# Rebalancing the last normalisation rows across engines and reordering the round-1 recurrence and FFN work

A Trainium2 kernel in raw Bass, reviewed for correctness before it was run.

## The reference

~~~python
import numpy as np
import jax
import jax.numpy as jnp
def _softmax(x, axis=-1):
    return jax.nn.softmax(x, axis=axis)
def _gelu(x):
    return jax.nn.gelu(x, approximate=True)
def _silu(x):
    return jax.nn.silu(x)
def _sigmoid(x):
    return jax.nn.sigmoid(x)
def _layernorm(x, axis=-1, eps=1e-05):
    m = jnp.mean(x, axis=axis, keepdims=True)
    v = jnp.var(x, axis=axis, keepdims=True)
    return (x - m) / jnp.sqrt(v + eps)
def _scatter_add(tgt, idx, src, axis=0):
    return tgt.at[idx].add(src)
def _segment_sum(src, seg, n):
    return jax.ops.segment_sum(src, seg, n)
kernel_name = 'mk_seq_postln_d1_jaxref_r4_e7b352'
def setup_inputs(seed: int=0):
    np.random.seed(seed)
    _w = jnp.asarray
    def _L0_attn_setup():
        import jax, jax.numpy as jnp
        import numpy as np
        import math
        B, T, C = (64, 128, 256)
        LAYER_ID, N_LAYER = (6, 12)
        def _wkv(w, u, k, v):
            b, t, c = k.shape
            def step(carry, kv):
                aa, bb, pp = carry
                kt, vt = kv
                ww = u + kt
                q = jnp.maximum(pp, ww)
                e1 = jnp.exp(pp - q)
                e2 = jnp.exp(ww - q)
                y = (e1 * aa + e2 * vt) / (e1 * bb + e2)
                ww2 = pp + w
                q2 = jnp.maximum(ww2, kt)
                e1 = jnp.exp(ww2 - q2)
                e2 = jnp.exp(kt - q2)
                return ((e1 * aa + e2 * vt, e1 * bb + e2, q2), y)
            init = (jnp.zeros((b, c), k.dtype), jnp.zeros((b, c), k.dtype), jnp.full((b, c), -1e+38, k.dtype))
            _, ys = jax.lax.scan(step, init, (jnp.swapaxes(k, 0, 1), jnp.swapaxes(v, 0, 1)))
            return jnp.swapaxes(ys, 0, 1)
        key = jax.random.key(seed)
        k1, k2, k3, k4, k5 = jax.random.split(key, 5)
        r01 = LAYER_ID / N_LAYER
        r10 = 1.0 - r01
        i = jnp.arange(C, dtype=jnp.float32)
        ddd = i / C
        time_decay = -5.0 + 8.0 * (i / (C - 1)) ** (0.7 + 1.3 * r01)
        zigzag = ((jnp.arange(C) + 1) % 3 - 1).astype(jnp.float32) * 0.5
        time_first = jnp.full((C,), math.log(0.3), jnp.float32) + zigzag
        time_mix_k = (ddd ** r10).reshape(1, 1, C)
        time_mix_v = (ddd ** r10 + 0.3 * r01).reshape(1, 1, C)
        time_mix_r = (ddd ** (0.5 * r10)).reshape(1, 1, C)
        x = jax.random.normal(k1, (B, T, C), jnp.float32)
        Wk = jax.random.normal(k2, (C, C), jnp.float32) * 0.02
        Wv = jax.random.normal(k3, (C, C), jnp.float32) * 0.02
        Wr = jax.random.normal(k4, (C, C), jnp.float32) * 0.02
        Wo = jax.random.normal(k5, (C, C), jnp.float32) * 0.02
        return {'x': x, 'time_decay': time_decay, 'time_first': time_first, 'time_mix_k': time_mix_k, 'time_mix_v': time_mix_v, 'time_mix_r': time_mix_r, 'Wk': Wk, 'Wv': Wv, 'Wr': Wr, 'Wo': Wo}
    _L0_attn_in = _L0_attn_setup()
    def _L0_ffn_setup():
        import jax, jax.numpy as jnp
        import numpy as np
        DIM = 256
        HIDDEN = 768
        SCALE = 1.0 / 127.0
        def _dequant(w_int, dtype):
            return w_int.astype(dtype) * jnp.asarray(SCALE, dtype)
        key = jax.random.key(seed)
        k_x, k_g, k_u, k_d = jax.random.split(key, 4)
        x = jax.random.normal(k_x, (4, 512, DIM), dtype=jnp.float32)
        w_gate = jax.random.randint(k_g, (HIDDEN, DIM), -127, 128, dtype=jnp.int32)
        w_up = jax.random.randint(k_u, (HIDDEN, DIM), -127, 128, dtype=jnp.int32)
        w_down = jax.random.randint(k_d, (DIM, HIDDEN), -127, 128, dtype=jnp.int32)
        return {'x': x, 'w_gate': w_gate, 'w_up': w_up, 'w_down': w_down}
    _L0_ffn_in = _L0_ffn_setup()
    _d = {'L0_attn_x': _L0_attn_in['x'], 'L0_attn_time_decay': _L0_attn_in['time_decay'], 'L0_attn_time_first': _L0_attn_in['time_first'], 'L0_attn_time_mix_k': _L0_attn_in['time_mix_k'], 'L0_attn_time_mix_v': _L0_attn_in['time_mix_v'], 'L0_attn_time_mix_r': _L0_attn_in['time_mix_r'], 'L0_attn_Wk': _L0_attn_in['Wk'], 'L0_attn_Wv': _L0_attn_in['Wv'], 'L0_attn_Wr': _L0_attn_in['Wr'], 'L0_attn_Wo': _L0_attn_in['Wo'], 'L0_ffn_w_gate': _L0_ffn_in['w_gate'], 'L0_ffn_w_up': _L0_ffn_in['w_up'], 'L0_ffn_w_down': _L0_ffn_in['w_down']}
    _x0 = _d['L0_attn_x']
    _d['L0_attn_x'] = jax.random.normal(jax.random.fold_in(jax.random.key(seed), 1), (1, 4096, 256), dtype=_x0.dtype)
    del _x0
    return _d
def reference(L0_attn_x, L0_attn_time_decay, L0_attn_time_first, L0_attn_time_mix_k, L0_attn_time_mix_v, L0_attn_time_mix_r, L0_attn_Wk, L0_attn_Wv, L0_attn_Wr, L0_attn_Wo, L0_ffn_w_gate, L0_ffn_w_up, L0_ffn_w_down):
    def _L0_attn_ref(x, time_decay, time_first, time_mix_k, time_mix_v, time_mix_r, Wk, Wv, Wr, Wo):
        import jax, jax.numpy as jnp
        import numpy as np
        import math
        B, T, C = (64, 128, 256)
        LAYER_ID, N_LAYER = (6, 12)
        def _wkv(w, u, k, v):
            b, t, c = k.shape
            def step(carry, kv):
                aa, bb, pp = carry
                kt, vt = kv
                ww = u + kt
                q = jnp.maximum(pp, ww)
                e1 = jnp.exp(pp - q)
                e2 = jnp.exp(ww - q)
                y = (e1 * aa + e2 * vt) / (e1 * bb + e2)
                ww2 = pp + w
                q2 = jnp.maximum(ww2, kt)
                e1 = jnp.exp(ww2 - q2)
                e2 = jnp.exp(kt - q2)
                return ((e1 * aa + e2 * vt, e1 * bb + e2, q2), y)
            init = (jnp.zeros((b, c), k.dtype), jnp.zeros((b, c), k.dtype), jnp.full((b, c), -1e+38, k.dtype))
            _, ys = jax.lax.scan(step, init, (jnp.swapaxes(k, 0, 1), jnp.swapaxes(v, 0, 1)))
            return jnp.swapaxes(ys, 0, 1)
        xx = jnp.pad(x, ((0, 0), (1, 0), (0, 0)))[:, :-1]
        xk = x * time_mix_k + xx * (1.0 - time_mix_k)
        xv = x * time_mix_v + xx * (1.0 - time_mix_v)
        xr = x * time_mix_r + xx * (1.0 - time_mix_r)
        k = jnp.einsum('btc,dc->btd', xk, Wk)
        v = jnp.einsum('btc,dc->btd', xv, Wv)
        sr = jax.nn.sigmoid(jnp.einsum('btc,dc->btd', xr, Wr))
        w = -jnp.exp(time_decay)
        rwkv = sr * _wkv(w, time_first, k, v)
        return jnp.einsum('btc,dc->btd', rwkv, Wo)
    def _L0_ffn_ref(x, w_gate, w_up, w_down):
        import jax, jax.numpy as jnp
        import numpy as np
        DIM = 256
        HIDDEN = 768
        SCALE = 1.0 / 127.0
        def _dequant(w_int, dtype):
            return w_int.astype(dtype) * jnp.asarray(SCALE, dtype)
        wg = _dequant(w_gate, x.dtype)
        wu = _dequant(w_up, x.dtype)
        wd = _dequant(w_down, x.dtype)
        gate = jnp.einsum('bsd,hd->bsh', x, wg)
        up = jnp.einsum('bsd,hd->bsh', x, wu)
        h = jax.nn.silu(gate) * up
        return jnp.einsum('bsh,dh->bsd', h, wd)
    x = L0_attn_x
    x = _layernorm(x + _L0_attn_ref(x, L0_attn_time_decay, L0_attn_time_first, L0_attn_time_mix_k, L0_attn_time_mix_v, L0_attn_time_mix_r, L0_attn_Wk, L0_attn_Wv, L0_attn_Wr, L0_attn_Wo), axis=-1)
    x = _layernorm(x + _L0_ffn_ref(x, L0_ffn_w_gate, L0_ffn_w_up, L0_ffn_w_down), axis=-1)
    return x
_drawn_inputs = setup_inputs
def setup_inputs(seed=0):
    import zlib
    import numpy as np
    out = dict(_drawn_inputs(seed))
    spreads = {}
    factors = {'L0_attn_time_first': 8.0,
     'L0_attn_time_mix_k': 8.0,
     'L0_attn_time_mix_v': 5.546,
     'L0_attn_time_mix_r': 8.0,
     'L0_attn_Wk': 8.0,
     'L0_attn_Wr': 8.0}
    for name, (base, spread) in spreads.items():
        noise = np.random.default_rng([zlib.crc32(name.encode()), seed]).standard_normal(out[name].shape)
        drawn = base * np.exp(spread * noise) if base else spread * noise
        out[name] = jnp.asarray(drawn.astype(out[name].dtype))
    for name, factor in factors.items():
        out[name] = (out[name] * factor).astype(out[name].dtype)
    return out
~~~

## The kernel before

This version passed the check below.

Parts that the change does not touch are left out, as marked.

~~~python
import concourse.bass as bass
from concourse import mybir
from contextlib import ExitStack
def rwkv_swiglu_kernel(nc: bass.Bass, xT: bass.AP, x: bass.AP, params: bass.AP, wk: bass.AP, wv: bass.AP,
                       wr: bass.AP, wo: bass.AP, wg: bass.AP, wu: bass.AP, wd: bass.AP, out: bass.AP):
    f32 = mybir.dt.float32
    f32r = mybir.dt.float32r
    i32 = mybir.dt.int32
    ALU = mybir.AluOpType
    ACT = mybir.ActivationFunctionType
    P = 128
    T, C = x.shape
    H = wd.shape[0]
    N = 512
    NC = T // N + 1
    CH = C // P
    NT = N // P
    NM = H // P
    NP = NM - 2
    NH = 3
    SCALE = 1.0 / 127.0
    EPS = 1e-5
    EXACT = 4096.0
    START = -1e38
    DECAY, FIRST, MIX = 0, 1, 2
    K, V, R = range(3)
    IN_NEW, IN_OLD, OUT = range(3)
    NW = 3
    CAP = 30.0
# ... lines 30 to 33 left out
    with ctx:
        def sb(name, shape, dt=f32):
            return ctx.enter_context(nc.sbuf_tensor(name, shape, dt))
        def ps(name, shape):
            return ctx.enter_context(nc.psum_tensor(name, shape, f32))
        def sem(name):
            return ctx.enter_context(nc.semaphore(name))
# ... lines 41 to 196 left out
        stats2_ready = sem("stats2_ready")
        mv2_ready = sem("mv2_ready")
        lnv2_ready = sem("lnv2_ready")
        rstd2_ready = sem("rstd2_ready")
        shift2_ready = sem("shift2_ready")
        y_ready = sem("y_ready")
        stored_tail = sem("stored_tail")
        y_upper_ready = sem("y_upper_ready")
        hhi_last_ready = sem("hhi_last_ready")
        y_last_ready = sem("y_last_ready")
        block = ctx.enter_context(nc.Block())
        def first(c):
            return isinstance(c, int) and c == 0
        def last(c):
            return isinstance(c, int) and c == NC - 1
        def steps(c):
            return N // 2 if isinstance(c, int) and c in (0, NC - 1) else N
        def start(c):
            return 0 if first(c) else c * N - N // 2
        def xt_of(c):
            return xt2 if isinstance(c, int) and c == 2 else xt
        def x1_of(c):
            return x1_last if last(c) else x1
        def gate_bank(c):
            return bank_c if last(c) else bank_a
        def up_bank(c):
            return bank_d if last(c) else bank_b
        def halved(c):
            return N // steps(c)
        def lows_ahead(c):
            return c * NP if first(c) else c * NP + (NM - NP)
        def place(c, i):
            return (1, 0, 2)[i] if isinstance(c, int) and c == 2 else i
        @block.sync
        def _(sp):
            def rows(c):
                return bass.ds(0 if first(c) else c * NT - NT // 2, steps(c) // P)
            def load_xt(c):
                if isinstance(c, int) and c == 3:
                    sp.wait_ge(last_steps_done, 1)
                    sp.wait_ge(r1_mixed, CH)
                elif not (isinstance(c, int) and c < 3):
                    sp.wait_ge(mixed, (c - 2) * (3 * CH))
                sp.dma_start(xt_of(c)[:, :, 0:steps(c) + 1],
                             xT_v[:, :, bass.ds(start(c), steps(c) + 1)]).then_inc(xt2_in if isinstance(c, int) and c == 2
                                                                                     else xt_in, 16)
            def load_xrow(c):
                if not first(c):
                    sp.wait_ge(res1_ready, c * 2)
                sp.dma_start(xrow[:, 0:steps(c) // P, :],
                             x_v[:, rows(c), :]).then_inc(xrow_in, 16)
            def store(c):
                sp.wait_ge(y_ready, c * NT + NT)
                sp.dma_start(out_v[:, rows(c), :], y[:, 0:steps(c) // P, :]).then_inc(stored, 16)
            def store_lower():
                c = NC - 2
                sp.wait_ge(y_ready, c * NT + 2)
                sp.dma_start(out_v[:, bass.ds(c * NT - NT // 2, 2), :], y[:, 0:2, :]).then_inc(stored_tail, 16)
            def store_upper():
                c = NC - 2
                sp.wait_ge(y_ready, c * NT + 3)
                sp.wait_ge(y_upper_ready, 1)
                sp.dma_start(out_v[:, bass.ds(c * NT - NT // 2 + 2, 2), :], y[:, 2:4, :]).then_inc(stored_tail, 16)
            def store_last(q):
                c = NC - 1
                sp.wait_ge(y_last_ready, q + 1)
                sp.dma_start(out_v[:, bass.ds(c * NT - NT // 2 + q, 1), :], y_last[:, q:q + 1, :]).then_inc(stored_tail, 16)
            sp.dma_start(xt0[:, 0, :], xT_v[:, 0, 0:steps(0) + 1]).then_inc(xt00_in, 16)
            sp.dma_start(xt0[:, 1, :], xT_v[:, 1, 0:steps(0) + 1]).then_inc(xt01_in, 16)
            sp.dma_start(wkT[:, 1, :], wk[P:2 * P, :]).then_inc(wk1_in, 16)
            load_xt(1)
            sp.dma_start(wg_i[:, :, :], wg.rearrange("(h p) n -> p h n", p=P)).then_inc(wg_in, 16)
            sp.dma_start(wu_i[:, :, :], wu.rearrange("(h p) n -> p h n", p=P)).then_inc(wu_in, 16)
            sp.dma_start(wd_i[:, :, :], wd.rearrange("(m p) c -> p m c", p=P)).then_inc(wd_in, 16)
            sp.dma_start(woT[:, :, :], wo.rearrange("(h p) d -> p h d", p=P)).then_inc(wo_in, 16)
            load_xrow(0)
            load_xt(2)
            load_xrow(1)
            load_xt(3)
            load_xrow(2)
            load_xt(4)
            def store_and_loads(j):
                store(j - 2)
                load_xrow(j + 1)
                load_xt(j + 3)
            store_and_loads(2)
            with sp.Fori(3, NC - 4) as j:
                store_and_loads(j)
            store_and_loads(NC - 4)
            store(NC - 5)
            load_xrow(NC - 2)
            store(NC - 4)
            load_xrow(NC - 1)
            store(NC - 3)
            store_lower()
            store_upper()
            store_last(0)
            store_last(1)
            sp.wait_ge(stored, 16 * (NC - 2))
            sp.wait_ge(stored_tail, 4 * 16)
        @block.gpsimd
        def _(pool):
            def diff(c, h):
                if h == 0:
                    if c == 2:
                        pool.wait_ge(xt2_in, 16)
                    else:
                        pool.wait_ge(xt_in, (c if c < 2 else c - 1) * 16)
                n = steps(c)
                nc.gpsimd.tensor_tensor(dx[:, h, 0:n], xt_of(c)[:, h, 1:n + 1], xt_of(c)[:, h, 0:n],
                                        ALU.subtract).then_inc(dx_ready, 1)
            def mixing(c, s, i, h, count=1):
                pool.wait_ge(dx_scaled, (c - 1) * (3 * CH) + (place(c, i) * CH + h + 1))
                n = steps(c)
                nc.gpsimd.tensor_tensor(mix[:, s, i, h, 0:n], mix[:, s, i, h, 0:n], xt_of(c)[:, h, 0:n],
                                        ALU.add).then_inc(mixed, count)
            def den_sum(c, h):
                pool.wait_ge(bb_ready, c * CH + (h + 1))
                pool.wait_ge(wts_ready, c * (NW * CH) + (NW * h + NW))
                pool.wait_ge(rwkv_ready, c)
                n = steps(c)
                nc.gpsimd.tensor_tensor(den[:, h, 0:n], wts[:, OUT, h, 0:n], state[:, 1, h, 0:n],
                                        ALU.add).then_inc(den_ready, 1)
            def out_arg(c, h):
                pool.wait_ge(gap_ready, c * CH + (h + 1))
                n = steps(c)
                nc.gpsimd.tensor_scalar(wts[:, OUT, h, 0:n], gap[:, h, 0:n], par[:, FIRST, h:h + 1], CAP, ALU.add,
                                        ALU.min).then_inc(out_arg_ready, 1)
            def carry_max(c):
                pool.wait_ge(gap_ready, (c - 1) * CH + CH)
                n = steps(c - 1)
                nc.gpsimd.tensor_copy(pmax[:, :, 0:1], pmax[:, :, n:n + 1]).then_inc(pmax_carried, 1)
            def carry_state(c):
                pool.wait_ge(num_ready_dve, c)
                n = steps(c - 1)
                nc.gpsimd.tensor_copy(state[:, :, :, 0:1], state[:, :, :, n:n + 1]).then_inc(state_carried, 1)
            def norm2_upper(q):
                pool.wait_ge(rstd2_ready, NC - 1)
                pool.wait_ge(stored, (NC - 2) * 16)
                nc.gpsimd.tensor_scalar(y[:, q, :], res2[:, q, :], mv2[:, q, 0:1], rstd2[:, q:q + 1],
                                        ALU.subtract, ALU.mult).then_inc(y_upper_ready, 1)
            def low_part(c, m):
                pool.wait_ge(hhi_ready, c * NM + (m + 1))
                if not first(c):
                    pool.wait_ge(ffn_ready, c * 2)
                n = steps(c)
                nc.gpsimd.tensor_tensor(hlo[:, m, 0:n], hid[:, m % NH, 0:n], hhi[:, m, 0:n].bitcast(f32),
                                        ALU.subtract).then_inc(hlo_ready, 1)
            def mix_chunk(c, s, which=range(3)):
                for i in which:
                    for h in range(CH):
                        mixing(c, s, i, h)
            def diffs(c):
                for h in range(CH):
                    diff(c, h)
            def round_(j, s, ffn, ahead):
                if not last(j) and j > 1:
                    den_sum(j, 0)
                    den_sum(j, 1)
                if ffn:
                    for m in range(NM if j == 1 else NP):
                        low_part(j - 1, m)
                        if j == 1 and m == 1:
                            mixing(2, 0, V, 1)
                            den_sum(1, 0)
                        if j == 1 and m == 2:
                            den_sum(1, 1)
                if not last(j):
                    carry_state(j + 1)
                if ahead:
                    if j == 1:
                        pool.wait_ge(dx_scaled, 2 * (3 * CH))
                        pool.wait_ge(k2_mixed, CH)
                        diffs(3)
                    pool.wait_ge(rwkv_ready, j + 1)
                    if j == 1:
                        mixing(2, 0, R, 0)
                        mixing(2, 0, R, 1, CH + 1)
                    else:
                        diffs(j + 2)
                    mix_chunk(j + 2, s, [K, V] if j == 1 else range(3))
                if not last(j):
                    out_arg(j + 1, 0)
                    out_arg(j + 1, 1)
                    if not last(j + 1):
                        carry_max(j + 2)
                if j == 1:
                    mix_chunk(3, s, [R])
            nc.gpsimd.memset(ident[:, :], 0.0).then_inc(ident_zero, 1)
            pool.wait_ge(ident_zero, 1)
            nc.gpsimd.affine_select(out=ident[:, :], in_=ident[:, :], compare_op=ALU.not_equal, fill=1.0, base=0,
                                    pattern=[[-1, P]], channel_multiplier=1).then_inc(ident_ready, 1)
            for h in range(CH):
                pool.wait_ge(r0_scaled, h + 1)
                nc.gpsimd.tensor_tensor(mix0[:, R, h, :], mix0[:, R, h, :], xt0[:, h, 0:steps(0)],
                                        ALU.add).then_inc(r0_mixed, 1)
            pool.wait_ge(par_in, 16)
            out_arg(0, 0)
            diffs(1)
            out_arg(0, 1)
            carry_max(1)
            pool.wait_ge(rwkv_ready, 1)
            for w_out, w_int, w_in, w_ready in ((wg_r, wg_i, wg_in, wg_ready), (wu_r, wu_i, wu_in, wu_ready),
                                                (wd_r, wd_i, wd_in, wd_ready)):
                pool.wait_ge(w_in, 16)
                nc.gpsimd.tensor_copy(w_out[:, :, :], w_int[:, :, :]).then_inc(w_ready, 1)
            carry_state(1)
            out_arg(1, 0)
            out_arg(1, 1)
            carry_max(2)
            pool.wait_ge(dx_scaled, 3 * CH)
            for h in range(CH):
                pool.wait_ge(r1_mixed, h + 1)
                diff(2, h)
            mixing(2, 0, V, 0)
            pool.wait_ge(wide_ready, 1)
            any_wide = pool.value_load(wide[0:1, 0:1], min_val=0, max_val=1)
            with pool.If(any_wide == 1):
                pool.wait_ge(squares_ready, 6)
                pool.wait_ge(wg_ready, 1)
                pool.wait_ge(wu_ready, 1)
                for w_int, w_f32 in ((wg_i, wg_f), (wu_i, wu_f), (wd_i, wd_f)):
                    nc.gpsimd.tensor_copy(w_f32, w_int[:, :, :]).then_inc(ffn_w_f32_ready, 1)
# ... lines 420 to 429 left out
        def _(sc):
# ... lines 431 to 438 left out
            def scale_dx(c, s, i, h, count=1):
                sc.wait_ge(dx_ready, (c - 1) * CH + (h + 1))
                if not (isinstance(c, int) and c < 3):
                    sc.wait_ge([k_ready, v_ready, r_ready][i], (c - 1) * CH)
                n = steps(c)
# ... lines 444 to 449 left out
            def norm1(c):
                if last(c):
                    return
                sc.wait_ge(shift1_ready, c + 1)
                sc.wait_ge(x1T_ready, c * CH)
                sc.wait_ge(res2_ready, c * 2)
                for q in range(steps(c) // P):
                    nc.scalar.activation(x1_of(c)[:, q, :], res1[:, q, :], ACT.Identity, bias=shift1[:, q:q + 1],
                                         scale=rstd1[:, q:q + 1]).then_inc(x1_ready, halved(c))
            def norm2(c, rows):
                if 0 in rows:
                    sc.wait_ge(shift2_ready, c + 1)
# ... lines 462 to 464 left out
                    if not first(c):
                        sc.wait_ge(stored, c * 16)
                for q in rows:
                    nc.scalar.activation(y[:, q, :], res2[:, q, :], ACT.Identity, bias=shift2[:, q:q + 1],
                                         scale=rstd2[:, q:q + 1]).then_inc(y_ready, halved(c))
            def log_den(c):
                sc.wait_ge(den_ready, c * CH + CH)
                n = steps(c)
                nc.scalar.activation(den[:, :, 0:n], den[:, :, 0:n], ACT.Ln, scale=2.0).then_inc(ln_ready, 1)
# ... lines 474 to 501 left out
            def silu(c, m):
# ... lines 503 to 506 left out
                nc.scalar.activation(act[:, m % 2, 0:n], gate_bank(c)[:, m % 2, 0:n], ACT.Silu,
                                     scale=SCALE).then_inc(act_ready, 1)
            def hid_high(c, m):
                sc.wait_ge(hid_ready, c * NM + (m + 1))
                if not first(c):
# ... lines 512 to 514 left out
            def round_(j, s, ahead, nxt):
                sc.preload_act_table_set("silu_and_others")
                row_at = {1: 0, 2: 1, 3: 2, 4: 3} if not (isinstance(j, int) and j < 2) else {}
                for m in range(NM):
                    silu(j - 1, m)
                    if m == 0 and not (isinstance(j, int) and j == 1):
                        receptance(j)
                    if m == 1 and isinstance(j, int) and j == 1:
                        scale_dx(2, 0, V, 1)
                    if m == 3:
                        hid_high(j - 1, m - 1)
                    if m in row_at and row_at[m] < steps(j - 2) // P:
                        norm2(j - 2, [row_at[m]])
                    if m not in (0, 3) and not (last(j) and m == NM - 1):
                        hid_high(j - 1, m - 1)
                    if m == 2 and isinstance(j, int) and j == 1:
                        receptance(j)
                sc.preload_act_table_set("natural_log_exp_and_others")
                log_den(j)
                if not last(j):
                    hid_high(j - 1, NM - 1)
                reciprocal(j)
                if last(j):
                    hid_high(j - 1, NM - 2)
                    hid_high(j - 1, NM - 1)
                if isinstance(j, int) and j == 1:
                    scale_dx(2, 0, R, 0, CH + 1)
                    scale_dx(2, 0, R, 1)
                if ahead:
                    scale_chunk(j + 2, s)
                first_norm(j, nxt)
            def first_norm(j, nxt):
                if last(j):
                    for q in range(steps(j) // P):
                        rstd_row(j, q, mv1, lnv1, rstd1, mv1_ready, lnv1_ready, rstd1_ready)
                else:
                    rstd(j, mv1, lnv1, rstd1, mv1_ready, lnv1_ready, rstd1_ready)
                norm1(j)
                if not first(j) and not last(j):
                    rstd(j - 1, mv2, lnv2, rstd2, mv2_ready, lnv2_ready, rstd2_ready)
                if nxt:
                    weights(j + 1, 0, range(2))
# ... lines 557 to 561 left out
            def range_check(n, i):
# ... lines 563 to 566 left out
                w_half = w_int[:, i * half:(i + 1) * half, :].rearrange("p a b -> p (a b)")
                nc.scalar.activation(res2[:, :, :].rearrange("p a b -> p (a b)")[:, 0:H], w_half, ACT.Square,
                                     scale=1.0 / EXACT,
                                     accum_out=squares[:, 2 * n + i:2 * n + i + 1]).then_inc(squares_ready, 1)
# ... lines 571 to 599 left out
            range_check(2, 0)
            range_check(2, 1)
            first_norm(0, True)
            scale_dx(2, 0, V, 0)
            round_(1, 1, True, True)
            round_(2, 0, True, True)
            with sc.Fori(3, NC - 2, 2) as j:
                round_(j, 1, True, True)
                round_(j + 1, 0, True, True)
            round_(NC - 2, 1, False, True)
            round_(NC - 1, 0, False, False)
            sc.preload_act_table_set("silu_and_others")
            for m in range(NM):
                silu(NC - 1, m)
                if m > 0:
                    hid_high(NC - 1, m - 1)
            sc.preload_act_table_set("natural_log_exp_and_others")
            rstd(NC - 2, mv2, lnv2, rstd2, mv2_ready, lnv2_ready, rstd2_ready)
            norm2(NC - 2, range(3))
            rstd_row(NC - 1, 0, mv2_last, lnv2_last, rstd2_last, mv2_ready, lnv2_ready, rstd2_ready)
            rstd_row(NC - 1, 1, mv2_last, lnv2_last, rstd2_last, mv2_ready, lnv2_ready, rstd2_ready)
        @block.vector
        def _(dve):
            def running_max(c, h):
                dve.wait_ge(k_ready, c * CH + (h + 1))
                if not first(c):
                    dve.wait_ge(pmax_carried, c)
                n = steps(c)
                nc.vector.tensor_tensor_scan(pmax[:, h, 1:n + 1], neg_decay[:, h:h + 1].broadcast_to([P, n]),
                                             bank_a[:, h, 0:n], pmax[:, h, 0:1], ALU.add,
                                             ALU.max).then_inc(pmax_ready, 1)
            def gaps(c, h):
                dve.wait_ge(pmax_ready, c * CH + (h + 1))
                n = steps(c)
                nc.vector.tensor_tensor(gap[:, h, 0:n], bank_a[:, h, 0:n], pmax[:, h, 0:n],
                                        ALU.subtract).then_inc(gap_ready, 1)
            def exp_args(c, h, which=(IN_NEW, IN_OLD)):
                dve.wait_ge(gap_ready, c * CH + (h + 1))
# ... lines 638 to 643 left out
            def scan_bb(c, h):
# ... lines 645 to 648 left out
                nc.vector.tensor_tensor_scan(state[:, 1, h, 1:n + 1], wts[:, IN_OLD, h, 0:n], wts[:, IN_NEW, h, 0:n],
                                             state[:, 1, h, 0:1], ALU.mult, ALU.add).then_inc(bb_ready, 1)
            def new_kv(c, h):
                dve.wait_ge(v_ready, c * CH + (h + 1))
                n = steps(c)
                nc.vector.tensor_tensor(kv[:, h, 0:n], wts[:, IN_NEW, h, 0:n], bank_d[:, h, 0:n],
                                        ALU.mult).then_inc(kv_ready, 1)
            def scan_aa(c, h):
                dve.wait_ge(kv_ready, c * CH + (h + 1))
                n = steps(c)
                nc.vector.tensor_tensor_scan(state[:, 0, h, 1:n + 1], wts[:, IN_OLD, h, 0:n], kv[:, h, 0:n],
                                             state[:, 0, h, 0:1], ALU.mult, ALU.add).then_inc(aa_ready, 1)
            def den_sum(c):
                dve.wait_ge(bb_ready, c * CH + CH)
                dve.wait_ge(wts_ready, c * (NW * CH) + NW * CH)
# ... lines 664 to 666 left out
                nc.vector.tensor_tensor(den[:, :, 0:n], wts[:, OUT, :, 0:n], state[:, 1, :, 0:n],
                                        ALU.add).then_inc(den_ready, CH)
            def num_new(c):
                dve.wait_ge(wts_ready, c * (NW * CH) + NW * CH)
# ... lines 671 to 673 left out
                nc.vector.tensor_tensor(num[:, :, 0:n], wts[:, OUT, :, 0:n], bank_d[:, :, 0:n],
                                        ALU.mult).then_inc(num_parts, 1)
            def numerator(c):
                dve.wait_ge(num_parts, c + 1)
# ... lines 678 to 681 left out
            def gate_num(c):
# ... lines 683 to 685 left out
                nc.vector.scalar_tensor_tensor(out=num[:, :, 0:n], in0=recv[:, :, 0:n], scalar=1.0, in1=num[:, :, 0:n],
                                               op0=ALU.add, op1=ALU.mult).then_inc(gated, 1)
            def divide(c):
                dve.wait_ge(gated, c + 1)
# ... lines 690 to 693 left out
                nc.vector.tensor_tensor(rwkv[:, :, 0:n], num[:, :, 0:n], den[:, :, 0:n],
                                        ALU.mult).then_inc(rwkv_ready, 1)
            def row_stats(c, res, stats, res_ready, stats_ready, tiles=None):
                for q in tiles or range(steps(c) // P):
                    if q % 2 == 0:
                        dve.wait_ge(res_ready, c * 2 + halved(c) * (q // 2 + 1))
                    nc.vector.bn_stats(stats[:, q, :], res[:, q, :]).then_inc(stats_ready, halved(c))
            def mean_var(c, stats, mv, mv_ready):
                for q in range(steps(c) // P):
                    nc.vector.bn_aggr(mv[:, q, :], stats[:, q, :]).then_inc(mv_ready, halved(c))
# ... lines 704 to 715 left out
            def residual2_row(c, q):
                dve.wait_ge(ffn_ready, c * 2 + q + 1)
                nc.vector.scalar_tensor_tensor(out=res2_last[:, q, :], in0=ffn[:, 2 * q, :], scalar=SCALE * SCALE,
                                               in1=x1_last[:, q, :], op0=ALU.mult, op1=ALU.add).then_inc(res2_ready, 1)
            def stats_row(c, q, res, stats, mv, res_ready, stats_ready, mv_ready):
                dve.wait_ge(res_ready, c * 2 + q + 1)
# ... lines 722 to 724 left out
            def norm_row(c, q, out, res, mv, rs, rstd_ready, ready, count):
                dve.wait_ge(rstd_ready, c + q + 1)
                nc.vector.tensor_scalar(out[:, q, :], res[:, q, :], mv[:, q, 0:1], rs[:, q:q + 1],
                                        ALU.subtract, ALU.mult).then_inc(ready, count)
            def norm_rows(c, out, res, mv, rs, rstd_ready, ready, count):
                dve.wait_ge(rstd_ready, c + 1)
                for q in range(steps(c) // P):
                    nc.vector.tensor_scalar(out[:, q, :], res[:, q, :], mv[:, q, 0:1], rs[:, q:q + 1],
                                            ALU.subtract, ALU.mult).then_inc(ready, count)
            def shift_rows1(c):
                dve.wait_ge(rstd1_ready, c + 1)
                nt = steps(c) // P
                nc.vector.scalar_tensor_tensor(out=shift1[:, 0:nt], in0=mv1[:, 0:nt, 0], scalar=-1.0, in1=rstd1[:, 0:nt],
                                               op0=ALU.mult, op1=ALU.mult).then_inc(shift1_ready, 1)
            def x1_low(c, h):
                dve.wait_ge(x1hi_ready, c * CH + (h + 1))
# ... lines 741 to 743 left out
                nc.vector.tensor_tensor(x1lo[:, h, 0:n], bank_b[:, h, 0:n], x1hi[:, h, 0:n].bitcast(f32),
                                        ALU.subtract).then_inc(x1lo_ready, 1)
            def product(c, m):
                dve.wait_ge(act_ready, c * NM + (m + 1))
                dve.wait_ge(up_ready, c * NM + (m + 1))
                if m >= NH:
                    dve.wait_ge(hlo_ready, lows_ahead(c) + (m - NH + 1))
                elif c == 1 or (m < NH - (NM - NP) and not first(c)):
                    dve.wait_ge(hlo_ready, lows_ahead(c - 1) + (m + NM - NH + 1))
                n = steps(c)
                nc.vector.tensor_tensor(hid[:, m % NH, 0:n], up_bank(c)[:, m % 2, 0:n], act[:, m % 2, 0:n],
                                        ALU.mult).then_inc(hid_ready, 1)
            def low_part(c, m):
                dve.wait_ge(hhi_ready, c * NM + (m + 1))
                if not first(c):
                    dve.wait_ge(ffn_ready, c * 2)
                n = steps(c)
                nc.vector.tensor_tensor(hlo[:, m, 0:n], hid[:, m % NH, 0:n], hhi[:, m, 0:n].bitcast(f32),
                                        ALU.subtract).then_inc(hlo_last_ready, 1)
            def split_last():
                c = NC - 1
                m = NM - 1
                n = steps(c)
                dve.wait_ge(hid_ready, c * NM + NM)
                dve.wait_ge(ffn_ready, c * 2)
                nc.vector.tensor_copy(hhi[:, m, 0:n], hid[:, m % NH, 0:n]).then_inc(hhi_last_ready, 1)
                dve.wait_ge(hhi_last_ready, 1)
                nc.vector.tensor_tensor(hlo[:, m, 0:n], hid[:, m % NH, 0:n], hhi[:, m, 0:n].bitcast(f32),
                                        ALU.subtract).then_inc(hlo_last_ready, 1)
            def residual2(c, banks=range(2)):
                if not first(c) and not last(c):
                    dve.wait_ge(y_ready, c * NT)
                for b in banks:
                    dve.wait_ge(ffn_ready, c * 2 + halved(c) * (b + 1))
                    nc.vector.scalar_tensor_tensor(out=(res2_last if last(c) else res2)[:, 2 * b:2 * b + 2, :], in0=ffn[:, 2 * b:2 * b + 2, :],
                                                   scalar=SCALE * SCALE, in1=x1_of(c)[:, 2 * b:2 * b + 2, :],
                                                   op0=ALU.mult, op1=ALU.add).then_inc(res2_ready, halved(c))
            def shift_rows2(c):
                dve.wait_ge(rstd2_ready, c + 1)
                nt = steps(c) // P
                nc.vector.scalar_tensor_tensor(out=shift2[:, 0:nt], in0=mv2[:, 0:nt, 0], scalar=-1.0, in1=rstd2[:, 0:nt],
                                               op0=ALU.mult, op1=ALU.mult).then_inc(shift2_ready, 1)
            def round_(j, ffn, nxt):
                def hidden(m):
                    if ffn:
                        product(j - 1, m)
                if not (isinstance(j, int) and j == 1):
                    begin_recurrence(j)
                    scan_bb(j, 1)
# ... lines 793 to 801 left out
                else:
# ... lines 803 to 807 left out
                    hidden(3)
                if first(j) or last(j):
                    den_sum(j)
                hidden(4)
                if j == 1:
                    hidden(5)
                numerator(j)
                if last(j):
                    gate_num(j)
                    hidden(5)
# ... lines 818 to 820 left out
                else:
# ... lines 822 to 828 left out
                    if j == 1:
                        mix_k2(0)
                        mix_k2(1)
                if last(j):
                    dve.wait_ge(xrow_in, j * 16 + 16)
                    dve.wait_ge(x1_ready, j * NT)
# ... lines 835 to 876 left out
                exp_args(j + 1, 0)
                shift_rows2(j - 1)
                exp_args(j + 1, 1)
                x1_low(j, 0)
                x1_low(j, 1)
            def mix_r1(h):
                dve.wait_ge(dx_ready, h + 1)
                nc.vector.scalar_tensor_tensor(out=mix[:, 1, R, h, :], in0=dx[:, h, :], scalar=par[:, MIX + R, h:h + 1],
                                               in1=xt[:, h, 0:N], op0=ALU.mult, op1=ALU.add).then_inc(r1_mixed, 1)
            def mix_k2(h):
                dve.wait_ge(dx_ready, CH + h + 1)
                nc.vector.scalar_tensor_tensor(out=mix[:, 0, K, h, :], in0=dx[:, h, :], scalar=par[:, MIX + K, h:h + 1],
                                               in1=xt2[:, h, 0:N], op0=ALU.mult, op1=ALU.add).then_inc(k2_mixed, 1)
            def range_flag():
                dve.wait_ge(squares_ready, 6)
# ... lines 892 to 902 left out
            def norm_stats1(c):
                residual1_stats(c)
                dve.wait_ge(stats1_ready, c * NT + NT)
                mean_var(c, stats1, mv1, mv1_ready)
            nc.vector.memset(eps[:, :], EPS)
            nc.vector.memset(zeros[:, :], 0.0).then_inc(zeros_ready, 1)
# ... lines 909 to 911 left out
            def mix0_step(i, h):
                dve.wait_ge(dx0_ready, h + 1)
                nc.vector.scalar_tensor_tensor(out=mix0[:, i, h, :], in0=dx0[:, h, :],
                                               scalar=par[:, MIX + i, h:h + 1], in1=xt0[:, h, 0:steps(0)],
                                               op0=ALU.mult, op1=ALU.add).then_inc(kv0_mixed, 1)
            for h in range(CH):
                dve.wait_ge(xt00_in if h == 0 else xt01_in, 16)
                nc.vector.tensor_tensor(dx0[:, h, :], xt0[:, h, 1:steps(0) + 1], xt0[:, h, 0:steps(0)],
                                        ALU.subtract).then_inc(dx0_ready, 1)
                if h == 0:
                    dve.wait_ge(par_in, 16)
# ... lines 923 to 925 left out
            dve.wait_ge(decay_exp, 1)
            nc.vector.tensor_scalar(neg_decay[:, :], decay[:, :], -1.0, None, ALU.mult).then_inc(decay_ready, 1)
            dve.wait_ge(consts_ready, 1)
            dve.wait_ge(decay_ready, 1)
            for h in range(CH):
                running_max(0, h)
                gaps(0, h)
                exp_args(0, h)
            round_(0, False, True)
            round_(1, True, True)
            round_(2, True, True)
            for j in range(3, NC - 2):
                round_(j, True, True)
            round_(NC - 2, True, True)
            round_(NC - 1, True, False)
            for m in range(NM):
                product(NC - 1, m)
                if m in (1, 2, 3, 4):
                    row_stats(NC - 2, res2, stats2, res2_ready, stats2_ready, [m - 1])
            dve.wait_ge(stats2_ready, (NC - 1) * NT)
            split_last()
            mean_var(NC - 2, stats2, mv2, mv2_ready)
            residual2_row(NC - 1, 0)
            shift_rows2(NC - 2)
            stats_row(NC - 1, 0, res2_last, stats2, mv2_last, res2_ready, stats2_ready, mv2_ready)
            residual2_row(NC - 1, 1)
            stats_row(NC - 1, 1, res2_last, stats2, mv2_last, res2_ready, stats2_ready, mv2_ready)
            norm_row(NC - 1, 0, y_last, res2_last, mv2_last, rstd2_last, rstd2_ready, y_last_ready, 1)
            norm_row(NC - 1, 1, y_last, res2_last, mv2_last, rstd2_last, rstd2_ready, y_last_ready, 1)
        @block.tensor
        def _(pe):
            def keep_warm(bank, times):
                for _ in range(times):
                    nc.tensor.matmul(bank[:, 0, 0:C], zeros[:, 0:P], zeros[:, :], start=True, stop=True)
            def project(c, s, i, halves=range(CH)):
                w, bank, ready = ((wkT, bank_a, k_ready), (wvT, bank_d, v_ready), (wrT, bank_c, r_ready))[i]
                if isinstance(c, int) and c == 1:
                    pe.wait_ge(r1_mixed, CH)
                elif isinstance(c, int) and c == 2 and i == K:
                    pe.wait_ge(k2_mixed, CH)
                else:
                    pe.wait_ge(mixed, (c - 2) * (3 * CH) + (place(c, i) + 1) * CH)
                n = steps(c)
                if i == K:
                    pe.wait_ge(gap_ready, c * CH)
                    if not (isinstance(c, int) and c < 2):
                        pe.wait_ge(res2_ready, (c - 1) * 2)
                elif i == V:
# ... lines 974 to 1186 left out
def kernel(**inputs):
# ... lines 1188 to 1205 left out
    args = [nc.dram_tensor(k, v.shape, mybir.dt.from_np(v.dtype), kind="ExternalInput").ap()
            for k, v in arrays.items()]
    out = nc.dram_tensor("out", x.shape, mybir.dt.float32, kind="ExternalOutput").ap()
# ... lines 1209 to 1212 left out
~~~

## The change

The change shortens the kernel's tail by sharing out the second layernorm of chunk NC-2: ScalarE keeps rows 0 and 1, VectorE takes row 2 and GpSimd keeps row 3. The upper half is stored first, on a joint `y_upper_ready` count of 2. In round 1 the last high part of chunk 0's hidden rows moves ahead of the logarithm, and the first denominator sum moves ahead of a mixing step. GpSimd's mixing for chunk 3 is held until `shift_rows1(1)` has run. `carry_state` gains an explicit wait for the denominator sums that read the state it overwrites.

~~~diff
--- before.py
+++ after.py
@@ -253,10 +253,9 @@
                 sp.wait_ge(y_ready, c * NT + 2)
                 sp.dma_start(out_v[:, bass.ds(c * NT - NT // 2, 2), :], y[:, 0:2, :]).then_inc(stored_tail, 16)
             def store_upper():
                 c = NC - 2
-                sp.wait_ge(y_ready, c * NT + 3)
-                sp.wait_ge(y_upper_ready, 1)
+                sp.wait_ge(y_upper_ready, 2)
                 sp.dma_start(out_v[:, bass.ds(c * NT - NT // 2 + 2, 2), :], y[:, 2:4, :]).then_inc(stored_tail, 16)
             def store_last(q):
                 c = NC - 1
                 sp.wait_ge(y_last_ready, q + 1)
@@ -287,10 +286,10 @@
             load_xrow(NC - 2)
             store(NC - 4)
             load_xrow(NC - 1)
             store(NC - 3)
+            store_upper()
             store_lower()
-            store_upper()
             store_last(0)
             store_last(1)
             sp.wait_ge(stored, 16 * (NC - 2))
             sp.wait_ge(stored_tail, 4 * 16)
@@ -327,8 +326,9 @@
                 n = steps(c - 1)
                 nc.gpsimd.tensor_copy(pmax[:, :, 0:1], pmax[:, :, n:n + 1]).then_inc(pmax_carried, 1)
             def carry_state(c):
                 pool.wait_ge(num_ready_dve, c)
+                pool.wait_ge(den_ready, c * CH)
                 n = steps(c - 1)
                 nc.gpsimd.tensor_copy(state[:, :, :, 0:1], state[:, :, :, n:n + 1]).then_inc(state_carried, 1)
             def norm2_upper(q):
                 pool.wait_ge(rstd2_ready, NC - 1)
@@ -356,10 +356,10 @@
                 if ffn:
                     for m in range(NM if j == 1 else NP):
                         low_part(j - 1, m)
                         if j == 1 and m == 1:
+                            den_sum(1, 0)
                             mixing(2, 0, V, 1)
-                            den_sum(1, 0)
                         if j == 1 and m == 2:
                             den_sum(1, 1)
                 if not last(j):
                     carry_state(j + 1)
@@ -373,8 +373,10 @@
                         mixing(2, 0, R, 0)
                         mixing(2, 0, R, 1, CH + 1)
                     else:
                         diffs(j + 2)
+                    if j == 1:
+                        pool.wait_ge(shift1_ready, 2)
                     mix_chunk(j + 2, s, [K, V] if j == 1 else range(3))
                 if not last(j):
                     out_arg(j + 1, 0)
                     out_arg(j + 1, 1)
@@ -529,10 +531,12 @@
                         hid_high(j - 1, m - 1)
                     if m == 2 and isinstance(j, int) and j == 1:
                         receptance(j)
                 sc.preload_act_table_set("natural_log_exp_and_others")
+                if isinstance(j, int) and j == 1:
+                    hid_high(0, NM - 1)
                 log_den(j)
-                if not last(j):
+                if not last(j) and not (isinstance(j, int) and j == 1):
                     hid_high(j - 1, NM - 1)
                 reciprocal(j)
                 if last(j):
                     hid_high(j - 1, NM - 2)
@@ -614,9 +618,9 @@
                 if m > 0:
                     hid_high(NC - 1, m - 1)
             sc.preload_act_table_set("natural_log_exp_and_others")
             rstd(NC - 2, mv2, lnv2, rstd2, mv2_ready, lnv2_ready, rstd2_ready)
-            norm2(NC - 2, range(3))
+            norm2(NC - 2, range(2))
             rstd_row(NC - 1, 0, mv2_last, lnv2_last, rstd2_last, mv2_ready, lnv2_ready, rstd2_ready)
             rstd_row(NC - 1, 1, mv2_last, lnv2_last, rstd2_last, mv2_ready, lnv2_ready, rstd2_ready)
         @block.vector
         def _(dve):
@@ -759,8 +763,13 @@
                     dve.wait_ge(ffn_ready, c * 2)
                 n = steps(c)
                 nc.vector.tensor_tensor(hlo[:, m, 0:n], hid[:, m % NH, 0:n], hhi[:, m, 0:n].bitcast(f32),
                                         ALU.subtract).then_inc(hlo_last_ready, 1)
+            def norm2_row(q):
+                dve.wait_ge(rstd2_ready, NC - 1)
+                dve.wait_ge(stored, (NC - 2) * 16)
+                nc.vector.tensor_scalar(y[:, q, :], res2[:, q, :], mv2[:, q, 0:1], rstd2[:, q:q + 1],
+                                        ALU.subtract, ALU.mult).then_inc(y_upper_ready, 1)
             def split_last():
                 c = NC - 1
                 m = NM - 1
                 n = steps(c)
@@ -942,12 +951,13 @@
                 product(NC - 1, m)
                 if m in (1, 2, 3, 4):
                     row_stats(NC - 2, res2, stats2, res2_ready, stats2_ready, [m - 1])
             dve.wait_ge(stats2_ready, (NC - 1) * NT)
+            mean_var(NC - 2, stats2, mv2, mv2_ready)
             split_last()
-            mean_var(NC - 2, stats2, mv2, mv2_ready)
+            shift_rows2(NC - 2)
+            norm2_row(2)
             residual2_row(NC - 1, 0)
-            shift_rows2(NC - 2)
             stats_row(NC - 1, 0, res2_last, stats2, mv2_last, res2_ready, stats2_ready, mv2_ready)
             residual2_row(NC - 1, 1)
             stats_row(NC - 1, 1, res2_last, stats2, mv2_last, res2_ready, stats2_ready, mv2_ready)
             norm_row(NC - 1, 0, y_last, res2_last, mv2_last, rstd2_last, rstd2_ready, y_last_ready, 1)
~~~

## The check

The check is the build for the chip, then a run in the instruction-level simulator with its race detector on. The run must end, and the outputs must be finite and agree with the reference within bounds. The ways it can end:

A. it passes
B. a data race: two accesses to the same memory (SBUF, PSUM or DRAM) that nothing orders, a PSUM bank conflict among them
C. a semaphore race: a wait that different increments can meet, or an increment or clear that is not ordered with a wait and can change what the wait sees
D. deadlock or hang: instructions wait on each other for ever, whether the build finds the cycle, the simulator stops, or the run times out
E. NaN or inf turns up in an output or on the way
F. wrong values: finite, but they differ from the reference by more than the check allows
G. a read of memory that was never written or still holds another tile's data, or an access out of bounds
H. the build refuses the kernel: no space, an operand or instruction that the hardware rules do not allow, or a check of the builder such as low-precision accumulation
I. the chip stops the program with an error

## The review, before the run

Constants: T=4096 gives NC=9, with CH=2, NT=4, NM=6, NP=4, NH=3. Chunks 0 and 8 have 256 steps, the others 512.

**Tail counts.** `norm2(NC-2, range(2))` takes `y_ready` from 28 to 30, and `store_lower` waits for `c * NT + 2` = 30. The only wait for 31 was in `store_upper`, and it is removed. `residual2(7)` needs only 28.

`y_upper_ready` now receives one increment from VectorE and one from GpSimd, in no fixed order. Its visible wait is for 2, the full total, so no subset can satisfy it. `stored_tail` already counts several unordered completions against their total.

**y row 2.**
- The new writer waits `stored >= (NC - 2) * 16` = 112, which is all of store(0) to store(6). The earlier DMA reads are therefore finished, and so are the ScalarE writes those stores waited for.
- It reads `mv2` and `rstd2` after `rstd2_ready >= 8`. ScalarE raises that after consuming `mv2_ready`, so the read of VectorE's own `mean_var` result is ordered across the engine pipeline.
- `res2` was already waited for by `row_stats`. Chunk 8 uses `res2_last`, `mv2_last` and `rstd2_last`, so nothing overwrites the inputs.
- The formula is the one GpSimd uses for its row.

**Tail order.** `mean_var(7)` follows the wait for stats2_ready 32. ScalarE's read of the old `mv2` was finished when `shift_rows2(6)` waited for rstd2_ready 7, and the read by `shift_rows2(6)` itself is covered when `residual2(7)` waits for y_ready 28, since `norm2(6)` waits for shift2_ready 7. `stats_row(8, …)` reuses `stats2` only after `shift_rows2(7)` has waited for rstd2_ready 8, so `mean_var` is done by then.

VectorE now waits for ScalarE's `rstd(7)` before `residual2_row(8, 0)`. That `rstd` needs `hid_high(8, 4)` and mv2_ready 32, both supplied by earlier VectorE instructions. `split_last` still precedes this wait, so the last down-projection is fed. SP issues store(6) before `store_upper`, so the `stored` wait closes no cycle.

**hid_high before log_den in round 1.** `hid_high(0, 5)` needs `product(0, 5)`, which needs hlo_ready 3, which is GpSimd's `low_part(0, 2)`. None of these needs `log_den(1)`. VectorE issues `hidden(5)` before `numerator(1)` and well before `divide`.

The old order also gave a path from den_sum(1) through log_den, hid_high(0,5) and low_part(0,5) to `carry_state(2)`. That path is gone, and `pool.wait_ge(den_ready, c * CH)` replaces it. The counts are 2 for carry_state(1), 4 for carry_state(2) and 16 for carry_state(8). VectorE's `den_sum(8)` cannot add early, because its scan needs the state carried by carry_state(8). `reciprocal` directly after `log_den` already occurs for the last chunk.

**den_sum(1,0) before mixing(2,0,V,1).** `den_sum` needs bb_ready 3, wts_ready 9 and rwkv_ready 1. A cycle would need chunk 1's first scan to sit behind chunk 2's V projection. That projection overwrites `bank_d`, which chunk 1's `new_kv` and `num_new` still read. The scan's exact place is in omitted lines. `low_part(0, 2)` stood behind `den_sum` before as well. `mixed` still reaches 2, then 6.

**Wait for shift1_ready 2.** This is the place that deserves the least trust. GpSimd holds mixing(3), out_arg(2) and carry_max(3) until `shift_rows1(1)`.
- That step needs `rstd(1)`. Before it ScalarE needs `scale_chunk(3)`, which needs dx_ready 6 and projections of chunks 0 and 1 (count 4).
- `diffs(3)` and mixing(2,R) come before the new wait.
- `running_max(2)` needs pmax_carried 2, already given.
- out_arg(2) feeds `weights(2)`, which ScalarE runs after `norm1(1)`, itself a waiter on the same shift.
- carry_max(3) and mixing(3) feed later rounds.

No cycle appears.

**Legality.** VectorE `tensor_scalar` with two fp32 [P,1] scalars matches `norm_row`. PSUM use is unchanged.

Chances: A 0.86, B 0.05, C 0.03, D 0.04, E 0.002, F 0.01, G 0.003, H 0.004, I 0.001.
Forecast: A

## The result

The version passed the check. It also gave the right result on a Trainium2 chip.

## An earlier try

An earlier version of this change failed with a data race:

~~~text
RaceCondition: Single-core race (core 0)
WRITE(state) without proper synchronization with prior op READ(state) which is Pool instruction #30, but this WRITE is only synchronized with Pool instructions through #29.
Prior Instruction I-229 :  PL TensorTensor wait:S[rwkv_ready]>=1 out=[dt.float32@den_set+512:[[1024, 128], [1, 512]]] in=[dt.float32@wts_set+2560:[[3072, 128], [1, 512]], dt.float32@state_set+1539:[[2052, 128], [1, 512]]] op=AluOpType.add  update:S[den_ready]++1
Current Instruction I-237 :  PL TensorCopy wait:S[num_ready_dve]>=2 out=[dt.float32@state_set:[[2052, 128], [513, 4]]] in=[dt.float32@state_set+512:[[2052, 128], [513, 4]]]  update:S[state_carried]++1
~~~

From that version to this one:

~~~diff
--- before.py
+++ after.py
@@ -321,18 +321,19 @@
                 n = steps(c)
                 nc.gpsimd.tensor_scalar(wts[:, OUT, h, 0:n], gap[:, h, 0:n], par[:, FIRST, h:h + 1], CAP, ALU.add,
                                         ALU.min).then_inc(out_arg_ready, 1)
             def carry_max(c):
                 pool.wait_ge(gap_ready, (c - 1) * CH + CH)
                 n = steps(c - 1)
                 nc.gpsimd.tensor_copy(pmax[:, :, 0:1], pmax[:, :, n:n + 1]).then_inc(pmax_carried, 1)
             def carry_state(c):
                 pool.wait_ge(num_ready_dve, c)
+                pool.wait_ge(den_ready, c * CH)
                 n = steps(c - 1)
                 nc.gpsimd.tensor_copy(state[:, :, :, 0:1], state[:, :, :, n:n + 1]).then_inc(state_carried, 1)
             def norm2_upper(q):
                 pool.wait_ge(rstd2_ready, NC - 1)
                 pool.wait_ge(stored, (NC - 2) * 16)
                 nc.gpsimd.tensor_scalar(y[:, q, :], res2[:, q, :], mv2[:, q, 0:1], rstd2[:, q:q + 1],
                                         ALU.subtract, ALU.mult).then_inc(y_upper_ready, 1)
             def low_part(c, m):
                 pool.wait_ge(hhi_ready, c * NM + (m + 1))
~~~

## Which parts matter

Each of these was run through the same check:

- the change without its part at lines 257 to 258 (from `sp.wait_ge(y_ready, c * NT + 3)`) of the kernel before: deadlocked ("DeadlockException: Deadlock detected! / simulate(): machine quiescent with 5 timeline(s) still parked — deadlock: /   core 0 I-141: parked on SemWait { wait: SyncWait { sync_type: semaphore, id: 187, ant_name: Some("y_ready"), wait_mode: sem_ge_imm, wait_value: Some(31), wait_reg: None }, receive_overhead_ns: 0 }")
- the change without its part at lines 291 to 331 (from `store_lower()`) of the kernel before: failed with a data race ("RaceCondition: Single-core race (core 0) / WRITE(state) without proper synchronization with prior op READ(state) which is Pool instruction #30, but this WRITE is only synchronized with Pool instructions through #29. / Prior Instruction I-229 :  PL TensorTensor wait:S[rwkv_ready]>=1 out=[dt.float32@den_set+512:[[1024, 128], [1, 512]]] in=[dt.float32@wts_set+2560:[[3072, 128], [1, 512]], dt.float32@state_set+1539:[[2052, 128], [1, 512]]] op=AluOpType.add  update:S[den_ready]++1")
- the change without its part at lines 763 to 949 (from `def split_last():`) of the kernel before: deadlocked ("DeadlockException: Deadlock detected! / simulate(): machine quiescent with 5 timeline(s) still parked — deadlock: /   core 0 I-141: parked on SemWait { wait: SyncWait { sync_type: semaphore, id: 189, ant_name: Some("y_upper_ready"), wait_mode: sem_ge_imm, wait_value: Some(2), wait_reg: None }, receive_overhead_ns: 0 }")

## Why

**carry_state(2) against den_sum(1, 1).** `carry_state(2)` writes slot 0 of all four rows of `state` and reads slot 512. `den_sum(1, 1)`, earlier on GpSimd, reads slots 0 to 511 of `state[:, 1, 1, …]` through `state[:, 1, h, 0:n]`: the read starts at 1539 = 3 * 513, that row's slot 0. So the two overlap there.

`pool.wait_ge(num_ready_dve, c)` waits for VectorE's numerator, which does not itself wait for `den_sum(1, 1)`. Before the change an indirect path served: ScalarE ran `log_den(1)`, which waits for den_ready 4, and only then `hid_high(0, 5)`. GpSimd's `low_part(0, 5)` waited for that before `carry_state(2)`. With `hid_high(0, NM - 1)` ahead of `log_den(j)`, hhi_ready 6 no longer implies den_ready 4.

The earlier try shows the result. Its message names the read of `state` by the instruction that writes `den_set+512` under `S[rwkv_ready]>=1`, which is h = 1 and c = 1, and the write under `S[num_ready_dve]>=2`, which is `carry_state(2)`. GpSimd was known complete only one instruction short of the read. That fits the path that remains: `product(0, 5)` waits for hlo_ready 3, so `low_part(0, 2)` is covered, and `den_sum(1, 1)` is issued right after it. `den_sum(1, 0)`, still earlier, is covered by the same accident.

The diff from the earlier try is the single line `pool.wait_ge(den_ready, c * CH)`. For c = 2 it asks for 4: two from VectorE for chunk 0 and one from each of chunk 1's sums. No smaller subset reaches 4, so a wait for 3 would have left `den_sum(1, 1)` open (not run). The run without lines 291 to 331 drops this line together with the store order and reports the same race.

**y_ready.** Chunk 0 gives 2 * 2, chunks 1 to 6 give 24, and `norm2(NC - 2, range(2))` gives 2, so the total is 30. `store_lower` asks for 30. With the old wait kept in `store_upper`, SP parked on `y_ready` 31. ScalarE's last increment lies in that `norm2`, and no later instruction on any engine could supply another.

**y_upper_ready.** `norm2_row(2)` adds one and GpSimd's `norm2_upper` adds one; the wait is for 2. Without the VectorE part SP parked on `y_upper_ready` at 2, since only one increment could come. Waiting for 1 would have let the store start with one row still unwritten (not run).

**Row 2 on VectorE.** `dve.wait_ge(stored, (NC - 2) * 16)` is 112, so store(6) has finished reading `y`. `dve.wait_ge(rstd2_ready, NC - 1)` is 8, which follows `mean_var(7)` by way of ScalarE. `mean_var` stands before `shift_rows2(7)`, as it did before the change; the reverse order would leave VectorE waiting for a `rstd(7)` that waits for `mean_var` (not run).

**shift1_ready 2.** In code order GpSimd runs `diffs(3)`, then this wait, then `mix_chunk(3, …)`. ScalarE runs `scale_chunk(3, …)`, then `rstd(1)`; VectorE's `shift_rows1(1)` follows that. `diffs(3)` supplies dx_ready before GpSimd stops, so ScalarE can go on. With the wait ahead of `diffs(3)`, GpSimd would wait for VectorE, VectorE for ScalarE and ScalarE for GpSimd (not run).

**Not settled.** No run isolates the shift1_ready wait, the `hid_high` move or the `den_sum(1, 0)` move; the pass shows only that they work together. No run shows whether the missing `den_ready` wait would have corrupted values.

## On a chip

This version also gave the right result on a Trainium2 chip, so little is left open for it beyond other timings, of which nothing is shown. No chip run of the earlier try is shown: the GPSIMD page of the Trainium skill says that consecutive Pool instructions are no barrier between the cores, but here the read and the write use the same partitions, so the racing version might or might not fail on silicon.

## The review in hindsight

The review was right, and the deciding step was this: "The old order also gave a path from den_sum(1) through log_den, hid_high(0,5) and low_part(0,5) to `carry_state(2)`. That path is gone, and `pool.wait_ge(den_ready, c * CH)` replaces it." The earlier try confirms both halves: without the line the detector reports exactly that pair, and with it the kernel passes.

Its tail counts of 30 for `y_ready` and 2 for `y_upper_ready` are also borne out, since the two runs that deadlocked each parked on one of those two semaphores.

It placed the least trust in the shift1_ready wait. Its argument that `diffs(3)` precedes the wait holds, but the place that had really failed was the ordering of `state`. The review did not say that `den_sum(1, 0)` stays covered through hlo_ready 3 while `den_sum(1, 1)` does not. That finer step was not needed for the verdict, because the wait for 4 covers both.

## What to carry to other kernels

When an instruction moves ahead of a wait, list every later instruction on other engines that relied on it for ordering, not only its direct reader: here moving `hid_high` before `log_den` freed a GpSimd write from a GpSimd read. Two instructions on one engine that touch the same bytes may depend on a path through other engines, so check for a direct wait on the reader's own semaphore, at a count that cannot be met without that reader's increment.

When work moves from one engine to another, recount both semaphores to their totals and recheck every wait on either: a wait one above the total parked the store in the two runs that deadlocked.
